# A change to a kernel

A Trainium2 kernel in raw Bass. Each change is traced through the code before it is run; then its result is given, and at the end why.

## The inputs

From the reference program:

~~~python
kernel_name = 'mk_decoder_postln_d1_seqx_r8_a140e9'
~~~

The reference program's inputs, by name, type and shape:

~~~text
x: float32 [32, 100, 128]
ctx_1024: float32 [32, 1444, 128]
L0_attn_W_r: float32 [128, 128]
L0_attn_b_r: float32 [128]
L0_attn_W_k: float32 [128, 128]
L0_attn_b_k: float32 [128]
L0_attn_W_v: float32 [128, 128]
L0_attn_b_v: float32 [128]
L0_attn_W_g: float32 [128, 128]
L0_attn_b_g: float32 [128]
L0_attn_W_o: float32 [128, 128]
L0_attn_b_o: float32 [128]
L0_attn_decay: float32 [16, 1, 1]
L0_attn_eta: float32 [16, 1, 1]
L0_attn_time_mix_r: float32 [1, 1, 128]
L0_attn_time_mix_k: float32 [1, 1, 128]
L0_attn_time_mix_v: float32 [1, 1, 128]
L0_attn_time_mix_g: float32 [1, 1, 128]
L0_attn_gn_weight: float32 [128]
L0_attn_gn_bias: float32 [128]
L0_xattn_Wq: float32 [128, 128]
L0_xattn_bq: float32 [128]
L0_xattn_Wk: float32 [128, 128]
L0_xattn_bk: float32 [128]
L0_xattn_Wv: float32 [128, 128]
L0_xattn_bv: float32 [128]
L0_xattn_Wo: float32 [128, 128]
L0_xattn_bo: float32 [128]
L0_ffn_gate_w: float32 [8, 128]
L0_ffn_gate_b: float32 [8]
L0_ffn_w1: float32 [8, 128, 128]
L0_ffn_b1: float32 [8, 128]
L0_ffn_w2: float32 [8, 128, 128]
L0_ffn_b2: float32 [8, 128]
L0_ffn_w3: float32 [8, 128, 128]
L0_ffn_b3: float32 [8, 128]
~~~

## The kernel

This version passes the check below. Parts that the changes do not touch are left out, as marked.

~~~python
from contextlib import ExitStack
import concourse.bass as bass
from concourse import mybir
F32 = mybir.dt.float32
BF16 = mybir.dt.bfloat16
I32 = mybir.dt.int32
U32 = mybir.dt.uint32
ALU = mybir.AluOpType
ACT = mybir.ActivationFunctionType
AX = mybir.AxisListType
RMAX = bass.bass_isa.ReduceOp.max
B, T, C = 32, 100, 128
H, D = 16, 8
S = 1444
E, TOPK = 8, 2
G = 4
NG = B // G
# ... lines 18 to 24 left out
SLOTS = 6
K_PART = (0, 0, 0, 1, 1, 2)
Q_PART = (0, 1, 2, 0, 1, 0)
ROWS = SLOTS * 16
UNITS = 2
UC = 4 * 2 * T
KC = (482, 482, 480)
NU = KT * UNITS
SS = 3
# ... lines 34 to 42 left out
def build(nc, xT, xn, ctxT, Wrkvg, brkvg, mix, WoT, vec_c, bias_t, dec_in, eta_in,
          Wq, Wk, Wv, Wxo, gate_wT, gate_b, dec_all_in, headsel_in, w1, w2, w3, b12, b3, ident_in, iota_in, out):
    with ExitStack() as ctx:
        def sb(name, shape, dt=F32):
            return ctx.enter_context(nc.sbuf_tensor(name, shape, dt))
        def sem(name):
            return ctx.enter_context(nc.semaphore(name))
        rkv_d = nc.dram_tensor("rkv_d", (B, T, 3 * C), F32).ap()
        wkv_d = nc.dram_tensor("wkv_d", (B, T, C), F32).ap()
        qparts_d = nc.dram_tensor("qparts_d", (3, C, B * T), BF16).ap()
        kparts_d = nc.dram_tensor("kparts_d", (2, 3, C, S), BF16).ap()
        ident = sb("ident", [128, 128])
        iota = sb("iota", [128, E])
# ... lines 56 to 70 left out
        gw_s = sb("gw_s", [C, E])
        gb_s = sb("gb_s", [T, E])
        eps_s = sb("eps_s", [128, 1])
        x1 = sb("x1", [T, B + 1, C])
# ... lines 75 to 78 left out
        qabs = sb("qabs", [C, B + 1])
        kabs = sb("kabs", [C, 4])
        kbound = sb("kbound", [C, 1])
        gate = sb("gate", [T, B, C])
        arena = sb("arena", [128, ARENA])
# ... lines 84 to 88 left out
        at = [0]
        def carve(n):
            o = at[0]
            at[0] += n
            assert at[0] <= ARENA, at[0]
# ... lines 94 to 97 left out
        over_wkv = at[0]
# ... lines 99 to 105 left out
        stage2 = at[0]
        at[0] = over_wkv
# ... lines 108 to 111 left out
        assert at[0] <= over_wkv + (T + 1) * 32
        at[0] = stage2
# ... lines 114 to 116 left out
        over_k = at[0]
# ... lines 118 to 124 left out
        attn = view(carve(C), C, rows=T).rearrange("p (h d) -> p h d", h=H)
        attnT = view(carve(T), T)
        at[0] = kst0
        rkv_nat = [per_batch(view(carve(G * 3 * C), G * 3 * C, rows=T)) for _ in range(2)]
        nat = [per_batch(view(carve(G * 512), G * 512, rows=T)) for _ in range(2)]
        assert at[0] <= over_k
        at[0] = 0
        natw = [per_batch(view(carve(G * C), G * C, rows=T)) for _ in range(2)]
        xin = [per_batch(view(carve(G * C), G * C, rows=T)) for _ in range(2)]
        osum = [per_batch(view(carve(G * C), G * C, rows=T)) for _ in range(2)]
        attT = [view(carve(GT), GT) for _ in range(2)]
        x1T = [view(carve(GT), GT) for _ in range(2)]
        qpart = [view(carve(3 * GT // 2), 3 * GT // 2, dt=BF16).rearrange("p (s n) -> p s n", s=3) for _ in range(2)]
        qres = view(carve(GT), GT)
        bst = view(carve(64), 64)
        assert at[0] <= over_wkv
        at[0] = 0
        kst = [view(o, PAIRS * S // 2, dt=BF16, rows=ROWS).rearrange("p (h n) -> p h n", h=PAIRS)
               for o in (kst0, carve(PAIRS * S // 2))]
# ... lines 144 to 154 stand in the diff
        cwT = [view(carve(GT), GT, rows=E) for _ in range(2)]
        lg, top, topf, oh = (view(carve(G * E), G * E, rows=T).rearrange("p (b e) -> p b e", b=G) for _ in range(4))
        topi = view(carve(G * 8), G * 8, rows=T, dt=U32).rearrange("p (b e) -> p b e", b=G)
        sm3 = view(carve(128), 128, rows=T)
        ps = ctx.enter_context(nc.psum_tensor("ps", [128, 8, 512], F32))
        wrkvg_in = sem("wrkvg_in")
        consts_in = sem("consts_in")
        experts_in = sem("experts_in")
        mixed_w = sem("mixed_w")
        xg_zero = sem("xg_zero")
        xg_in = [sem(f"xg_in{i}") for i in range(2)]
        proj_done = sem("proj_done")
        bias_done = sem("bias_done")
        sig_done = sem("sig_done")
        gated = sem("gated")
        kv_squared = sem("kv_squared")
        norm2_ready = sem("norm2_ready")
        norm_ready = sem("norm_ready")
        rkv_ready = sem("rkv_ready")
# ... lines 174 to 196 left out
        q_high = sem("q_high")
        qpart_ready = sem("qpart_ready")
        q_out = [sem(f"q_out{i}") for i in range(2)]
        ctx_in = [sem(f"ctx_in{i}") for i in range(2)]
        kpart_ready = sem("kpart_ready")
        kpart_out = sem("kpart_out")
        kst_in = [sem(f"kst_in{i}") for i in range(2)]
        chore_posted = sem("chore_posted")
        chore_taken = sem("chore_taken")
        score1 = sem("score1")
        score1_read = sem("score1_read")
        rmax_ready = sem("rmax_ready")
        amax_ready = sem("amax_ready")
        scored = sem("scored")
        dif_ready = sem("dif_ready")
        exp_done = sem("exp_done")
        pv_done = sem("pv_done")
        pool_set = sem("pool_set")
        stage2_set = sem("stage2_set")
# ... lines 216 to 222 stand in the diff
        logits_posted = sem("logits_posted")
        logits_ready = sem("logits_ready")
        gate_exp = sem("gate_exp")
        cw_ready = sem("cw_ready")
        cwT_posted = sem("cwT_posted")
        cwT_ready = sem("cwT_ready")
        base_posted = sem("base_posted")
        h1_posted = sem("h1_posted")
        h1_ready = sem("h1_ready")
        h2_posted = sem("h2_posted")
        h2_ready = sem("h2_ready")
# ... lines 234 to 239 stand in the diff
        ch3 = sem("ch3")
        var3 = sem("var3")
        std3 = sem("std3")
        block = ctx.enter_context(nc.Block())
        NCONST = 19
        def passed(eng):
            eng.sem_inc(waits_passed, 1)
        def chained(eng, sm, base):
            n = [0]
            def link(ins):
                n[0] += 1
                ins.then_inc(sm, 1)
                eng.wait_ge(sm, base + n[0])
            return link, n
        N_STEP = 13
        @block.sync
        def _(sp):
            def load_x(g):
                sp.dma_start(xg[g % 2][:, :, 1:T + 1], xT[:, g * G:(g + 1) * G, :]).then_inc(xg_in[g % 2], 16)
# ... lines 259 to 261 left out
            for dst, src in ((wrkvg, Wrkvg), (mix_s, mix)):
                sp.dma_start(dst[:], src).then_inc(wrkvg_in, 16)
# ... lines 264 to 266 left out
            for dst, src in ((b_rkvg, brkvg), (ident, ident_in), (iota, iota_in), (wo_s, WoT), (vecc, vec_c), (bias_s, bias_t), (dec, dec_in),
                             (root_eta, eta_in), (wq_s, Wq), (wk_s, Wk), (wv_s, Wv), (wxo_s, Wxo), (gw_s, gate_wT),
                             (gb_s, gate_b), (dec_all, dec_all_in), (headsel, headsel_in)):
                sp.dma_start(dst[:], src).then_inc(consts_in, 16)
# ... lines 271 to 290 left out
            def move_k(b, u):
# ... lines 292 to 300 left out
                for s in range(SLOTS):
                    sp.dma_start(kst[u][16 * s:16 * s + 16, :, :],
                                 kparts_d[u, K_PART[s]].rearrange("(h p) n -> p h n", p=16)).then_inc(kst_in[u], 16)
            def move_q(src, u):
                for s in range(SLOTS):
                    for e in range(2):
                        sp.dma_start(qst[u][16 * s + 8 * e:16 * s + 8 * e + 8, :, e, :],
                                     qparts_d[Q_PART[s], :, bass.ds(src * T, T)].rearrange(
                                         "(h e p) n -> e p h n", e=2, p=8)[e]).then_inc(kst_in[u], 16)
# ... lines 310 to 316 left out
                             ).then_inc(natw_in[u], 16)
                sp.dma_start(xin[u][:, :, :], xn[bass.ds(g * G, G)].rearrange("b t n -> t b n")
                             ).then_inc(natw_in[u], 16)
            def store_q(g, u):
                sp.wait_ge(qpart_ready, g + 1)
                passed(sp)
                sp.dma_start(qparts_d[:, :, bass.ds(g * GT, GT)].rearrange("s c n -> c s n"),
                             qpart[u][:, :, :]).then_inc(q_out[u], 16)
            load_group(0, 0)
            load_group(1, 1)
            sp.wait_ge(x_added, 1)
            load_group(2, 0)
            def q_out_x_in(g, u):
                store_q(g, u)
                sp.wait_ge(x_added, g + 2)
                passed(sp)
                load_group(g + 3, 1 - u)
            with sp.Fori(0, NG // 2 - 2) as gg:
                q_out_x_in(gg * 2, 0)
# ... lines 336 to 346 stand in the diff
                    passed(sp)
                    load_ctx(nxt, u)
                sp.wait_ge(scored, NU * b + 1)
                passed(sp)
                move_q(src, 1 - u)
                move_k(b + 1, 1 - u)
            with sp.Fori(0, B // 2 - 1) as i:
                around(2 * i, 0, 2 * i + 2, 2 * i + 1)
                around(2 * i + 1, 1, 2 * i + 3, 2 * i + 2)
# ... lines 356 to 366 stand in the diff
                    sp.wait_ge(out_ready, g + 1)
                    passed(sp)
                    sp.dma_start(out[bass.ds(g * G, G)].rearrange("b t n -> t b n"), fin[u][:, :, :]
                                 ).then_inc(out_stored[u], 16)
            for u in range(2):
                sp.wait_ge(out_stored[u], 16 * (NG // 2 + 1))
        @block.tensor
        def _(pe):
            def project_k(u, i):
                o = sum(KC[:i])
                return nc.tensor.matmul(ps[:, 7, 0:KC[i]], wk_s[:], ctx_s[u][:, o:o + KC[i]], start=True, stop=True)
            def project_v(u, i):
                for t in range(4 * i, 4 * i + 4):
                    m = rows_of(t)
                    last = nc.tensor.matmul(ps[0:m, 7, t % 4 * C:(t % 4 + 1) * C],
                                            ctx_s[u][:, t * 128:t * 128 + m], wv_s[:], start=True, stop=True)
                return last
            pe.wait_ge(mixed_w, 2)
            with pe.Fori(0, NG // 2) as gg:
                for u in range(2):
                    g = gg * 2 + u
                    pe.wait_ge(xg_in[u], 16 * (gg + 1))
# ... lines 389 to 419 left out
            with pe.Fori(0, NG // 2 - 1) as gg:
                for u in range(2):
                    output_projection(gg * 2 + u + 1, 1 - u)
                    q_projection(gg * 2 + u, u)
# ... lines 424 to 475 left out
            def attention(b, u):
# ... lines 477 to 479 left out
                pe.wait_ge(kst_in[u], (8 * (b - u) + 16) * 3 * SLOTS)
                with pe.If(flag):
# ... lines 482 to 489 left out
                    for n in range(NU):
# ... lines 491 to 497 left out
                        for at, name in CHORES:
                            if at == n:
                                chore(b, u, name)
                with pe.Else():
                    pe.sem_inc(score1, NU)
                    for n in range(NU):
# ... lines 504 to 509 left out
                        for at, name in CHORES:
                            if at == n:
# ... lines 512 to 517 left out
            with pe.Fori(0, B // 2) as i:
                attention(2 * i, 0)
                attention(2 * i + 1, 1)
            for n in (NU - 2, NU - 1):
                pv_unit(B - 1, 1, n)
            for name in ("sums", "attn", "out"):
                i = CHORE[name] - CHORE["sums"]
                if i == 0:
                    pe.wait_ge(acc_copied, B + 1)
                pe.wait_ge(chore_taken, PRO + NCH * B + i)
# ... lines 528 to 534 left out
            def transposed(g, u):
                pe.wait_ge(x2_ready, g + 1)
                for b in range(G):
                    last = nc.tensor.transpose(ps[:, 0, b * T:(b + 1) * T], x2[u][:, b, :], ident[0:T, 0:T])
                last.then_inc(x2T_posted, 1)
            def logits(g, u):
                pe.wait_ge(x2T_ready, g + 1)
                for b in range(G):
                    last = nc.tensor.matmul(ps[0:T, 1, b * E:(b + 1) * E], x2T[u][:, b * T:(b + 1) * T], gw_s[:],
                                            start=True, stop=True)
                last.then_inc(logits_posted, 1)
            def weighted_bias(g, u, part):
                if part == 0:
                    pe.wait_ge(cw_ready, g + 1)
                    for b in range(G):
                        last = nc.tensor.transpose(ps[0:E, 0, b * T:(b + 1) * T], cw[u][:, b, :], ident[0:T, 0:T])
                    last.then_inc(cwT_posted, 1)
                else:
                    pe.wait_ge(cwT_ready, g + 1)
                    passed(pe)
                    for b in range(G):
                        last = nc.tensor.matmul(ps[0:T, 1, b * C:(b + 1) * C], cwT[u][:, b * T:(b + 1) * T],
                                                b3_s[:, :], start=True, stop=True)
                    last.then_inc(base_posted, 1)
            def layer1(g, u, e):
                pe.wait_ge(h1_ready, g * E + e - 1 + 2)
                nc.tensor.matmul(ps[:, 2 + e % 2, 0:GT], wexp[0][:, e, :], x2T[u][:, :], start=True,
                                 stop=True).then_inc(h1_posted, 1)
            def layer2(g, u, e):
                pe.wait_ge(h1_ready, g * E + e + 1 + 2)
                nc.tensor.matmul(ps[:, 4 + e % 2, 0:GT], wexp[1][:, e, :], h1[e % 2][:, :], start=True,
                                 stop=True).then_inc(h2_posted, 1)
            def layer3(g, u, e):
                pe.wait_ge(h2_ready, g * E + e + 1)
                pe.wait_ge(h3_used, g * E + e - 1 + 2)
                for b in range(G):
                    last = nc.tensor.matmul(ps[0:T, 6 + e % 2, b * C:(b + 1) * C], h2[e % 2][:, b * T:(b + 1) * T],
                                            wexp[2][:, e, :], start=True, stop=True)
                last.then_inc(h3_posted, 1)
            def experts(g, u, last):
                for e in range(E + 2):
                    if e < E:
                        layer1(g, u, e)
                    if 1 <= e <= E:
# ... lines 579 to 589 stand in the diff
            logits(0, 0)
            with pe.Fori(0, NG // 2 - 1) as gg:
                experts(gg * 2, 0, False)
                experts(gg * 2 + 1, 1, False)
            experts(NG - 2, 0, False)
            experts(NG - 1, 1, True)
        @block.scalar
        def _(act):
            act.wait_ge(consts_in, 16 * 16)
            nc.scalar.activation(dec[:], dec[:], ACT.Sigmoid).then_inc(sig_done, 1)
            nc.scalar.activation(root_eta[:], root_eta[:], ACT.Sigmoid).then_inc(sig_done, 1)
            nc.scalar.activation(dec_all[:], dec_all[:], ACT.Sigmoid).then_inc(clip_sig, 1)
            act.wait_ge(sig_done, 2)
            nc.scalar.activation(root_eta[:], root_eta[:], ACT.Sqrt).then_inc(sig_done, 1)
            with act.Fori(0, NG // 2) as gg:
                for u in range(2):
                    g = gg * 2 + u
                    act.wait_ge(bias_done, g + 3)
                    nc.scalar.activation(kv_sq[:, :, :], nat[u][:, :, C:3 * C], ACT.Square).then_inc(kv_squared, 1)
# ... lines 609 to 644 left out
            def x1_and_q(g, u):
# ... lines 646 to 651 left out
                act.wait_ge(q_out[u], 8 * (g - u) + 16)
# ... lines 653 to 655 left out
            with act.Fori(0, NG // 2 - 1) as gg:
                for u in range(2):
                    scaled_wkv(gg * 2 + u + 1, 1 - u)
                    x1_and_q(gg * 2 + u, u)
# ... lines 660 to 662 left out
            def exps(b, u):
                act.wait_ge(flag_ready, b + 1)
                passed(act)
                flag = act.value_load(flags[0:1, 1 + u:2 + u], min_val=0, max_val=1)
                with act.If(flag):
                    for n in range(NU):
                        m = rows_of(n // 2)
                        act.wait_ge(dif_ready, NU * b + n + 1)
                        act.wait_ge(pv_done, NU * b + n + 1)
                        nc.scalar.activation(pexp[n % SS][0:m, :], dif[n % 2][0:m, :], ACT.Exp,
                                             scale=float(D) ** -0.5).then_inc(exp_done, 1)
                with act.Else():
                    for n in range(NU):
                        m = rows_of(n // 2)
                        act.wait_ge(pv_done, NU * b + n + 1)
                        act.wait_ge(scored, NU * b + n + 1)
                        nc.scalar.activation(pexp[n % SS][0:m, :].rearrange("p (a n) -> p a n", a=2),
                                             ps[0:m, 2 * (n % SS):2 * (n % SS) + 2, 0:400], ACT.Exp,
                                             scale=float(D) ** -0.5).then_inc(exp_done, 1)
# ... lines 682 to 719 stand in the diff
            for u in range(2):
                nc.gpsimd.memset(qst[u][:, :, :, :], 0.0).then_inc(pool_set, 1)
                nc.gpsimd.memset(vst[u][:, :, :, :], 0.0).then_inc(pool_set, 1)
                n += 2
                pool.wait_ge(pool_set, n)
                for e in range(2):
                    nc.gpsimd.memset(vst[u][:, :, :, 16 * e + D:16 * e + D + 1], 1.0).then_inc(pool_set, 1)
                    n += 1
            for i in (1, 2):
                nc.gpsimd.memset(pexp[i][:, :], 1.0).then_inc(pool_set, 1)
                n += 1
            pool.wait_ge(pool_set, n)
            pool.sem_inc(stage2_set, 1)
            pool.wait_ge(clip_flag, 1)
            may_clip = pool.value_load(flags[0:1, 0:1], min_val=0, max_val=1)
            with pool.If(may_clip):
                pool.sem_inc(rprod_ready, 1)
            with pool.Else():
                with pool.Fori(0, T // 2) as i:
                    for u in range(2):
                        t = 2 * i + u
                        pool.wait_ge(recur, (t + 1) * STEPS + 1)
                        nc.gpsimd.tensor_tensor(
                            rprod.rearrange("p (h i j) -> p h i j", h=4, i=D),
                            state[1 - u].rearrange("p (h i j) -> p h i j", h=4, i=D),
                            rkv[:, bass.ds(t, 1), 0:32].rearrange("p o (h d) -> p (o h) d", d=D).unsqueeze(
                                2).broadcast_to([128, 4, D, D]), ALU.mult).then_inc(rprod_ready, 1)
            def maxima(b, u):
# ... lines 748 to 754 left out
                with pool.Else():
                    pool.sem_inc(amax_ready, 1)
            with pool.Fori(0, B // 2) as i:
# ... lines 758 to 760 left out
        def _(dve):
            V = nc.vector
            for freed in (proj_done, bias_done, bias_done, gated):
                dve.sem_inc(freed, 1)
            for stored in (*rkv_out, *q_out, *out_stored):
                dve.sem_inc(stored, 16)
            for freed in (pv_done, amax_ready, rprod_ready):
                dve.sem_inc(freed, 1)
            dve.sem_inc(exp_done, NU)
            link, n = chained(dve, chain, 0)
            for u in range(2):
                link(V.memset(xg[u][:, :, 0:1], 0.0))
            dve.sem_inc(xg_zero, 1)
# ... lines 774 to 777 left out
            link(V.memset(qabs[:, B:B + 1], 0.0))
            link(V.memset(state[0][:, :], 0.0))
            dve.wait_ge(wrkvg_in, 16 * 2)
            link(V.tensor_scalar(mixc_s[:], mix_s[:], -1.0, 1.0, ALU.mult, ALU.add))
            V.tensor_tensor(w_now[:, :, :], wrkvg[:, :, :], mix_s[:].unsqueeze(2).broadcast_to([C, 4, C]),
                            ALU.mult).then_inc(mixed_w, 1)
            V.tensor_tensor(w_prev[:, :, :], wrkvg[:, :, :], mixc_s[:].unsqueeze(2).broadcast_to([C, 4, C]),
                            ALU.mult).then_inc(mixed_w, 1)
# ... lines 786 to 792 left out
            def finish(g, u):
                link, n = chained(dve, chain, g * n_a + n_pre)
# ... lines 795 to 799 left out
                V.tensor_tensor(gate[:, bass.ds(g * G, G), :], nat[u][:, :, 3 * C:4 * C], gsig[:, :, :],
                                ALU.mult).then_inc(gated, 1)
                dve.wait_ge(norm_ready, g + 1)
                link(V.tensor_scalar_max(nrm[:, :, :], nrm[:, :, :], 1e-12))
                link(V.reciprocal(nrm[:, :, :], nrm[:, :, :]))
                link(V.tensor_tensor(nrm[:, :, :], nrm[:, :, :],
                                     root_eta[:].unsqueeze(1).broadcast_to([T, G, 2 * H]), ALU.mult))
                dve.wait_ge(rkv_out[u], 8 * (g - u) + 16)
                V.tensor_tensor(rkv_nat[u][:, :, C:3 * C].rearrange("p b (h d) -> p b h d", d=D), kv8, nrm[:, :, :].unsqueeze(3).broadcast_to([T, G, 2 * H, D]),
                                ALU.mult).then_inc(rkv_ready, 1)
                dve.wait_ge(rkv_ready, g + 1)
                assert n[0] == n_a
            add_bias(0, 0)
            with dve.Fori(0, NG // 2 - 1) as gg:
                for u in range(2):
                    g = gg * 2 + u
# ... lines 816 to 820 left out
            link, n = chained(dve, chain, NG * n_a + n_pre)
            dve.wait_ge(clip_sig, 1)
            hd, he = dec_all[:, 0, :], dec_all[:, 1, :]
            link(V.scalar_tensor_tensor(clip_test[:, 0, :], hd, 2.0, he, ALU.mult, ALU.subtract))
            link(V.tensor_tensor(clip_test[:, 1, :], hd, hd, ALU.mult))
            link(V.tensor_scalar(clip_test[:, 2, :], clip_test[:, 1, :], -1.0, 1.0, ALU.mult, ALU.add))
            link(V.tensor_tensor(clip_test[:, 2, :], clip_test[:, 2, :], clip_test[:, 0, :], ALU.mult))
            link(V.tensor_tensor(clip_test[:, 1, :], clip_test[:, 1, :], he, ALU.mult))
            link(V.scalar_tensor_tensor(clip_test[:, 3, :], clip_test[:, 2, :], 28.0, clip_test[:, 1, :], ALU.mult,
                                        ALU.subtract))
# ... lines 831 to 834 left out
            def take_k(b, i, posted, base):
                link, n = chained(dve, chain, base)
# ... lines 837 to 843 left out
                V.scalar_tensor_tensor(kres[:, 0:w], p, vecc[:, 3:4], hi, ALU.add, ALU.subtract
# ... lines 845 to 847 left out
                V.tensor_tensor(lo, kres[:, 0:w], mid, ALU.subtract).then_inc(kpart_ready, 1)
                link(V.tensor_reduce(kabs[:, i:i + 1], hi, AX.X, ALU.max, apply_absolute_value=True))
                assert n[0] == n_k
                if i == 2:
                    V.tensor_reduce(kabs[:, 3:4], kabs[:, 0:3], AX.X, ALU.max).then_inc(chain, 1)
                    dve.wait_ge(chain, base + n_k + 1)
            def bound_scores(b):
                V.tensor_tensor(kbound[:], kabs[:, 3:4], qabs[:, bass.ds(b, 1)], ALU.mult).then_inc(kbound_ready, 1)
            def take_v(b, u, i, posted):
# ... lines 857 to 859 left out
                dst = vst[u].rearrange("p k h (e n) -> p (k h e) n", e=2)
                src = ps[:, 7, :].rearrange("p (k n) -> p k n", n=D)
                if i < 2:
                    V.tensor_copy(dst[:, 64 * i:64 * i + 64, 0:D], src).then_inc(chore_taken, 1)
                else:
                    V.tensor_copy(dst[:, 128:176, 0:D], src[:, 0:48, :])
                    V.tensor_copy(dst[0:LAST, 176:192, 0:D], src[0:LAST, 48:64, :]).then_inc(chore_taken, 1)
# ... lines 867 to 882 left out
            dve.sem_inc(recur, 1)
            dve.wait_ge(clip_flag, 1)
            may_clip = dve.value_load(flags[0:1, 0:1], min_val=0, max_val=1)
            with dve.If(may_clip):
                pr4 = prod[0][:, :, :, 0:D]
                with dve.Fori(0, T) as t:
                    link, n = chained(dve, recur, t * N_STEP + 1)
                    link(V.tensor_tensor(pr4, st4[0], over_i(vec_of(rkv, t, 32)), ALU.mult))
                    link(V.tensor_reduce(pred, pr4, AX.X, ALU.add))
                    link(V.tensor_tensor(pred, pred, vec_of(rkv, t, 64), ALU.subtract))
                    link(V.tensor_tensor(sth, sth, head(dec[:]), ALU.mult))
                    link(V.tensor_tensor(up4, over_j(pred), over_i(vec_of(rkv, t, 32)), ALU.mult))
                    link(V.tensor_tensor(state[0][:, :], state[0][:, :], upd[:, :], ALU.subtract))
                    link(V.tensor_tensor(upd[:, :], state[0][:, :], state[0][:, :], ALU.mult))
                    link(V.tensor_reduce(small[:, 4:8], upd.rearrange("p (h n) -> p h n", h=4), AX.X, ALU.add))
                    dve.sem_inc(step_ss, 1)
                    dve.wait_ge(step_n, t + 1)
                    link(V.tensor_scalar_max(small[:, 12:16], small[:, 8:12], 1.0))
                    link(V.reciprocal(small[:, 0:4], small[:, 12:16]))
                    link(V.tensor_tensor(sth, sth, head(small[:, 0:4]), ALU.mult))
                    link(V.tensor_tensor(pr4, st4[0], over_i(vec_of(rkv, t, 0)), ALU.mult))
                    link(V.tensor_reduce(vec_of(wkv, t + 1, 0), pr4, AX.X, ALU.add))
                    assert n[0] == N_STEP, n
            with dve.Else():
# ... lines 907 to 909 left out
                with dve.Fori(0, T // 2) as i:
                    for u in range(2):
# ... lines 912 to 914 left out
                        V.tensor_tensor(prod[u][:, :, :, 0:D], st4[u], over_i(vec_of(rkv, t, 32)),
                                        ALU.mult).then_inc(recur, 1)
# ... lines 917 to 920 left out
                        V.tensor_tensor(up4, over_j(pred), over_i(vec_of(rkv, t, 32)), ALU.mult).then_inc(recur, 1)
# ... lines 922 to 925 left out
                        V.tensor_tensor(state[1 - u][:, :], decayed[:, :], upd[:, :], ALU.subtract).then_inc(recur, 1)
# ... lines 927 to 929 left out
            link, n = chained(dve, chain, n_pre)
            bns = upd[:, 0:48].rearrange("p (h c n) -> p h c n", h=4, c=2)
            for h in range(4):
                for c in range(2):
                    last = V.bn_stats(bns[:, h, c, :], wkv[:, 50 * c + 1:50 * c + 51, 8 * h:8 * h + 8])
            link(last)
            for h in range(4):
                last = V.bn_aggr(small[:, 64 + 2 * h:66 + 2 * h], bns[:, h, :, :].rearrange("p c n -> p (c n)"))
# ... lines 938 to 941 left out
            link(V.reciprocal(small[:, 84:88], small[:, 80:84]))
            for h in range(4):
                w = wkv[:, 1:T + 1, 8 * h:8 * h + 8]
                last = V.tensor_scalar(w, w, small[:, 64 + 2 * h:65 + 2 * h], small[:, 84 + h:85 + h],
                                       ALU.subtract, ALU.mult)
# ... lines 947 to 952 left out
            def mix_in(link, g, u):
# ... lines 954 to 956 left out
                link(V.tensor_tensor(osum[u][:, :, :], osum[u][:, :, :], gate[:, bass.ds(g * G, G), :], ALU.mult))
                V.tensor_tensor(osum[u][:, :, :], osum[u][:, :, :], xin[u][:, :, :], ALU.add).then_inc(x_added, 1)
                dve.wait_ge(x_added, g + 1)
                for b in range(G):
                    last = V.bn_stats(bst[0:T, 6 * b:6 * b + 6], osum[u][:, b, :])
                link(last)
                passed(dve)
                for b in range(G):
                    last = V.bn_aggr(bst[0:T, 32 + 2 * b:34 + 2 * b], bst[0:T, 6 * b:6 * b + 6])
                last.then_inc(var_ready, 1)
            def split_q(link, g, u):
                dve.wait_ge(q_high, g + 1)
                link(V.scalar_tensor_tensor(qres[:, :], ps[:, 6 + u, 0:GT], vecc[:, 2:3], qpart[u][:, 0, :], ALU.add,
                                            ALU.subtract))
                link(V.tensor_copy(qpart[u][:, 1, :], qres[:, :]))
                V.tensor_tensor(qpart[u][:, 2, :], qres[:, :], qpart[u][:, 1, :], ALU.subtract
# ... lines 973 to 976 left out
            def normalise_x1(link, g, u):
                dve.wait_ge(std_ready, g + 2)
                link(V.reciprocal(bst[0:T, 44:48], bst[0:T, 40:44]))
                for b in range(G):
                    last = V.tensor_scalar(osum[u][:, b, :], osum[u][:, b, :], bst[0:T, 32 + 2 * b:33 + 2 * b],
                                           bst[0:T, 44 + b:45 + b], ALU.subtract, ALU.mult)
# ... lines 983 to 986 left out
            def x1_group(g, u, base, split):
                link, n = chained(dve, chain, base)
# ... lines 989 to 992 left out
                assert n[0] == n_mix + split * n_split, n
# ... lines 994 to 997 left out
            with dve.Fori(0, NG // 2 - 1) as gg:
                x1_group(gg * 2 + 1, 1, gg * (2 * n_c) + base_c, True)
                x1_group(gg * 2 + 2, 0, gg * (2 * n_c) + base_c + n_c, True)
            x1_group(NG - 1, 1, base_c + (NG - 2) * n_c, True)
            base2 = base_c + (NG - 1) * n_c
            link, n = chained(dve, chain, base2)
# ... lines 1004 to 1006 left out
            def take_bound(b, u, posted, base):
                dve.wait_ge(chore_posted, posted)
                V.tensor_reduce(clip_test[0:1, 0, 0:1], ps[0:1, 7, 0:H], AX.X, ALU.max).then_inc(chain, 1)
                dve.wait_ge(chain, base + 1)
# ... lines 1011 to 1015 left out
                dve.sem_inc(chore_taken, 1)
# ... lines 1017 to 1019 left out
            def take_sums(posted, base):
                link, n = chained(dve, chain, base)
                dve.wait_ge(chore_posted, posted)
                v = ps[0:T, 7, :].rearrange("p (h n) -> p h n", n=32)
                link(V.reciprocal(rden[:, :], v[:, :, D]))
                link(V.tensor_tensor(attn[:, :, :], v[:, :, 0:D], rden[:, :].unsqueeze(2).broadcast_to([T, H, D]),
                                     ALU.mult))
                assert n[0] == n_sums
# ... lines 1028 to 1037 left out
            def chore(b, u, name, base):
                posted = PRO + NCH * b + CHORE[name] + 1
                if name[0] == "k":
                    take_k(b + 1, int(name[1]), posted, base + n_k * int(name[1]))
                    if name == "k2":
                        bound_scores(b + 1)
                elif name == "bound":
                    take_bound(b + 1, 1 - u, posted, base + 3 * n_k + 1)
                elif name[0] == "v":
                    take_v(b + 1, 1 - u, int(name[1]), posted)
                elif name == "sums":
                    take_sums(posted, base + 3 * n_k + 1 + n_bound)
# ... lines 1050 to 1053 left out
            def attention(b, u, base):
# ... lines 1055 to 1058 left out
                with dve.If(flag):
                    for n in range(NU):
                        un, m = n % 2, rows_of(n // 2)
                        dve.wait_ge(score1, NU * b + n + 1)
                        src = ps[0:m, 2 * (n % SS):2 * (n % SS) + 2, 0:400]
                        dst = rmax[0:m, un * UC:(un + 1) * UC].rearrange("p (a n) -> p a n", a=2)
                        if n < UNITS:
                            V.tensor_copy(dst, src).then_inc(score1_read, 1)
                        else:
                            dve.wait_ge(score1_read, NU * b + n - 1)
                            V.tensor_tensor(dst, src, dst, ALU.max).then_inc(score1_read, 1)
                    dve.wait_ge(score1_read, NU * (b + 1))
                    dve.sem_inc(rmax_ready, 1)
                    dve.wait_ge(amax_ready, b + 2)
                    for n in range(NU):
# ... lines 1074 to 1076 left out
                        V.tensor_tensor(dif[un][0:m, :].rearrange("p (a n) -> p a n", a=2),
                                        ps[0:m, 2 * (n % SS):2 * (n % SS) + 2, 0:400],
                                        amax[0:m, un * UC:(un + 1) * UC].rearrange("p (a n) -> p a n", a=2),
                                        ALU.subtract).then_inc(dif_ready, 1)
                        for at, name in CHORES:
                            if at == n:
                                chore(b, u, name, base)
                with dve.Else():
                    dve.sem_inc(score1_read, NU)
                    dve.sem_inc(rmax_ready, 1)
                    dve.sem_inc(dif_ready, NU)
                    for _, name in CHORES:
                        chore(b, u, name, base)
            take_bound(0, 0, 7, base2)
            base2 += n_bound
            with dve.Fori(0, B // 2) as i:
                attention(2 * i, 0, i * (2 * n_b) + base2)
                attention(2 * i + 1, 1, i * (2 * n_b) + base2 + n_b)
            base2 += B * n_b
            copy_sums(B)
            take_sums(PRO + NCH * B + 1, base2)
# ... lines 1098 to 1118 stand in the diff
            def prepare(link, g, u, part, done):
# ... lines 1120 to 1128 stand in the diff
                elif part == 3:
                    dve.wait_ge(logits_posted, g + 1)
                    link(V.tensor_tensor(lg[:, :, :], ps[0:T, 1, 0:G * E].rearrange("p (b e) -> p b e", b=G),
                                         gb_s[:].unsqueeze(1).broadcast_to([T, G, E]), ALU.add))
                    link(V.tensor_reduce(sm3[:, 52:56], lg[:, :, :], AX.X, ALU.max))
                    V.tensor_tensor(lg[:, :, :], lg[:, :, :], wide(sm3[:, 52:56], E), ALU.subtract
                                    ).then_inc(logits_ready, 1)
                elif part == 4:
                    dve.wait_ge(gate_exp, g + 1)
                    link(V.tensor_reduce(sm3[:, 52:56], pr[u][:, :, :], AX.X, ALU.add))
                    link(V.reciprocal(sm3[:, 56:60], sm3[:, 52:56]))
                    link(V.tensor_tensor(pr[u][:, :, :], pr[u][:, :, :], wide(sm3[:, 56:60], E), ALU.mult))
                    passed(dve)
                    for b in range(G):
                        last = V.max(top[:, b, :], pr[u][:, b, :])
                    link(last)
                    passed(dve)
                    for b in range(G):
                        last = V.max_index(topi[:, b, :], top[:, b, :], pr[u][:, b, :])
                    link(last)
                    link(V.tensor_copy(topf[:, :, :], topi[:, :, :]))
                    iob = iota[0:T, :].unsqueeze(1).broadcast_to([T, G, E])
                    for k, dst in enumerate((cw[u], oh)):
                        last = V.tensor_tensor(dst[:, :, :], topf[:, :, k:k + 1].broadcast_to([T, G, E]), iob,
                                               ALU.is_equal)
                    link(last)
                    for k, dst in enumerate((cw[u], oh)):
                        last = V.tensor_tensor(dst[:, :, :], dst[:, :, :], pr[u][:, :, k:k + 1].broadcast_to(
                            [T, G, E]), ALU.mult)
                    link(last)
                    V.tensor_tensor(cw[u][:, :, :], cw[u][:, :, :], oh[:, :, :], ALU.add).then_inc(cw_ready, 1)
                elif part == 5:
                    dve.wait_ge(cwT_posted, g + 1)
                    V.tensor_copy(cwT[u][:, :], ps[0:E, 0, 0:GT]).then_inc(cwT_ready, 1)
                else:
                    dve.wait_ge(base_posted, g + 1)
                    link(V.tensor_tensor(x2[u][:, :, :], ps[0:T, 1, :].rearrange("p (b n) -> p b n", b=G),
# ... lines 1166 to 1175 stand in the diff
                        dve.wait_ge(h3_used, g * E + e + 2)
                    for b in range(G):
# ... lines 1178 to 1204 stand in the diff
    from concourse.bass_utils import run_bass_kernel_spmd
    a = {k: np.asarray(v) for k, v in inputs.items()}
    A, X, F = "L0_attn_", "L0_xattn_", "L0_ffn_"
    def wide(v, n):
        return np.ascontiguousarray(np.broadcast_to(v, (n,) + v.shape))
    order = (2 * (4 * np.arange(2)[:, None, None] + np.arange(4)) + np.arange(2)[:, None]).reshape(H)
    by_head = (D * order[:, None] + np.arange(D)).reshape(C)
    tm = np.stack([a[A + "time_mix_" + c].reshape(C) for c in "rkvg"], 1)
    arrays = {
        "xT": np.ascontiguousarray(a["x"].transpose(2, 0, 1)),
        "xn": a["x"],
        "ctxT": np.ascontiguousarray(a["ctx_1024"].transpose(0, 2, 1)),
        "Wrkvg": np.stack([a[A + "W_" + c].T for c in "rkvg"], 1),
        "brkvg": wide(np.concatenate([a[A + "b_" + c] for c in "rkvg"]), T),
        "mix": tm,
        "WoT": np.ascontiguousarray(a[A + "W_o"].T),
        "vec_c": np.stack([a[A + "gn_weight"], a[A + "gn_bias"], a[X + "bq"], a[X + "bk"]], 1),
        "bias_t": wide(np.stack([a[A + "b_o"], a[X + "bv"][by_head], a[X + "bo"], a[X + "bo"]]), T),
        "dec_in": np.repeat(a[A + "decay"].reshape(NQ, Q4), B, 0),
# ... lines 1224 to 1229 left out
        "w1": a[F + "w1"], "w2": a[F + "w2"], "w3": a[F + "w3"],
        "b12": np.ascontiguousarray(np.stack([a[F + "b1"], a[F + "b2"]]).transpose(2, 0, 1)),
        "b3": a[F + "b3"],
        "ident_in": np.eye(128, dtype=np.float32),
        "iota_in": wide(np.arange(E, dtype=np.float32), 128),
# ... lines 1235 to 1238 left out
    args.append(nc.dram_tensor("out_dram", (B, T, C), F32, kind="ExternalOutput").ap())
# ... lines 1240 to 1242 left out
~~~

## The check

Each version is built for the chip and then run in the instruction-level simulator with its race detector on. The run must end, and the outputs must be finite and agree with the reference within bounds. A version can fail by a data race, a semaphore race, a deadlock, NaN or inf, wrong values, a read of memory that it has not written, or a refusal by the build. The simulator fills memory that was never written with NaN and refuses most reads of bytes that still belong to an earlier tile.

## Change 1, to the kernel above

~~~diff
--- before.py
+++ after.py
@@ -144,11 +144,11 @@
         dif = [view(carve(UC), UC) for _ in range(2)]
         rmax = view(carve(2 * UC), 2 * UC)
         amax = view(carve(2 * UC), 2 * UC)
-        assert at[0] <= stage2
-        at[0] = 0
         wexp = [view(carve(E * C), E * C).rearrange("p (e n) -> p e n", e=E) for _ in range(3)]
         b12_s = view(carve(2 * E), 2 * E).rearrange("p (l e) -> p l e", l=2)
         b3_s = view(carve(C), C, rows=E)
+        assert at[0] <= stage2
+        at[0] = stage2
         x2, fin, pr, cw = ([view(carve(G * k), G * k, rows=T).rearrange("p (b n) -> p b n", b=G) for _ in range(2)]
                            for k in (C, C, E, E))
         x2T, h1, h2 = ([view(carve(GT), GT) for _ in range(2)] for _ in range(3))
@@ -216,7 +216,6 @@
         acc_copied = sem("acc_copied")
         kbound_ready = sem("kbound_ready")
         flag_ready = sem("flag_ready")
-        y_ready = sem("y_ready")
         x2_ready = sem("x2_ready")
         x2T_posted = sem("x2T_posted")
         x2T_ready = sem("x2T_ready")
@@ -234,6 +233,7 @@
         h3_posted = sem("h3_posted")
         h3_used = sem("h3_used")
         out_stored = [sem(f"out_stored{i}") for i in range(2)]
+        PRE, POST = 0, 64
         PRO = 7
         out_ready = sem("out_ready")
         waits_passed = sem("waits_passed")
@@ -336,11 +336,16 @@
                 q_out_x_in(gg * 2 + 1, 1)
             q_out_x_in(NG - 4, 0)
             store_q(NG - 3, 1)
+            sp.wait_ge(q_out[0], 32)
+            move_q(0, 0)
             store_q(NG - 2, 0)
             store_q(NG - 1, 1)
             for u in range(2):
                 sp.wait_ge(q_out[u], 16 * (NG // 2 + 1))
-            move_q(0, 0)
+            for dst, src in zip(wexp, (w1, w2, w3)):
+                sp.dma_start(dst[:, :, :], src.rearrange("e d o -> d e o")).then_inc(experts_in, 16)
+            sp.dma_start(b12_s[:, :, :], b12).then_inc(experts_in, 16)
+            sp.dma_start(b3_s[:, :], b3).then_inc(experts_in, 16)
             def around(b, u, nxt, src):
                 if nxt is not None:
                     sp.wait_ge(chore_posted, PRO + NCH * b)
@@ -356,11 +361,6 @@
             around(B - 2, 0, 0, B - 1)
             around(B - 1, 1, None, 0)
             sp.wait_ge(kst_in[0], 16 * 3 * SLOTS * (B // 2 + 1))
-            sp.wait_ge(y_ready, B)
-            for dst, src in zip(wexp, (w1, w2, w3)):
-                sp.dma_start(dst[:, :, :], src.rearrange("e d o -> d e o")).then_inc(experts_in, 16)
-            sp.dma_start(b12_s[:, :, :], b12).then_inc(experts_in, 16)
-            sp.dma_start(b3_s[:, :], b3).then_inc(experts_in, 16)
             with sp.Fori(0, NG // 2) as gg:
                 for u in range(2):
                     g = gg * 2 + u
@@ -579,11 +579,11 @@
                         layer2(g, u, e - 1)
                     if e >= 2:
                         layer3(g, u, e - 2)
-                    if e < 2:
-                        weighted_bias(g, u, e)
-                    if e == 4 and not last:
+                    if e in (1, 3):
+                        weighted_bias(g, u, e // 2)
+                    if e == 6 and not last:
                         transposed(g + 1, 1 - u)
-                    if e == 5 and not last:
+                    if e == 7 and not last:
                         logits(g + 1, 1 - u)
             pe.wait_ge(experts_in, 16 * 5)
             transposed(0, 0)
@@ -682,38 +682,42 @@
             with act.Fori(0, B // 2) as i:
                 exps(2 * i, 0)
                 exps(2 * i + 1, 1)
-            def std(k):
-                nc.scalar.activation(sm3[:, 40:44], sm3[:, 32:40].rearrange("p (h n) -> p h n", n=2)[:, :, 1],
+            def std(o):
+                nc.scalar.activation(sm3[:, o + 40:o + 44],
+                                     sm3[:, o + 32:o + 40].rearrange("p (h n) -> p h n", n=2)[:, :, 1],
                                      ACT.Sqrt, bias=eps_s[0:T]).then_inc(std3, 1)
             def gate_exps(g, u):
                 act.wait_ge(logits_ready, g + 1)
                 nc.scalar.activation(pr[u][:, :, :], lg[:, :, :], ACT.Exp).then_inc(gate_exp, 1)
-            def relus(g, u, last):
+            def relus(g, u, first, last):
                 for e in range(E + 1):
                     if e < E:
                         act.wait_ge(h1_posted, g * E + e + 1)
                         nc.scalar.activation(h1[e % 2][:, :], ps[:, 2 + e % 2, 0:GT], ACT.Relu,
                                              bias=b12_s[:, 0, e:e + 1]).then_inc(h1_ready, 1)
+                    if e == 0 and not first:
+                        act.wait_ge(var3, 2 * g + 1)
+                        std(POST)
                     if e >= 1:
                         act.wait_ge(h2_posted, g * E + e)
                         act.wait_ge(h3_posted, g * E + e - 2 + 2)
                         nc.scalar.activation(h2[(e - 1) % 2][:, :], ps[:, 4 + (e - 1) % 2, 0:GT], ACT.Relu,
                                              bias=b12_s[:, 1, e - 1:e]).then_inc(h2_ready, 1)
-                    if e == 4 and not last:
+                    if e == 3 and not last:
                         act.wait_ge(var3, 2 * g + 2)
-                        std(0)
+                        std(PRE)
                 if not last:
                     gate_exps(g + 1, 1 - u)
-                act.wait_ge(var3, 2 * g + 3 if not last else 2 * g + 2)
-                std(1)
             act.wait_ge(var3, 1)
-            std(0)
+            std(PRE)
             gate_exps(0, 0)
+            relus(0, 0, True, False)
             with act.Fori(0, NG // 2 - 1) as gg:
-                relus(gg * 2, 0, False)
-                relus(gg * 2 + 1, 1, False)
-            relus(NG - 2, 0, False)
-            relus(NG - 1, 1, True)
+                relus(gg * 2 + 1, 1, False, False)
+                relus(gg * 2 + 2, 0, False, False)
+            relus(NG - 1, 1, False, True)
+            act.wait_ge(var3, 2 * NG)
+            std(POST)
         @block.gpsimd
         def _(pool):
             n = 0
@@ -1098,21 +1102,20 @@
             take_attn(PRO + NCH * B + 2)
             take_out(B, PRO + NCH * B + 3)
             dve.wait_ge(chore_taken, PRO + NCH * B + 3)
-            dve.sem_inc(y_ready, B)
-            def stats(link, src):
+            def stats(link, src, o):
                 for b in range(G):
-                    last = V.bn_stats(sm3[:, 6 * b:6 * b + 6], src(b))
+                    last = V.bn_stats(sm3[:, o + 6 * b:o + 6 * b + 6], src(b))
                 link(last)
                 passed(dve)
                 for b in range(G):
-                    last = V.bn_aggr(sm3[:, 32 + 2 * b:34 + 2 * b], sm3[:, 6 * b:6 * b + 6])
+                    last = V.bn_aggr(sm3[:, o + 32 + 2 * b:o + 34 + 2 * b], sm3[:, o + 6 * b:o + 6 * b + 6])
                 last.then_inc(var3, 1)
-            def normalise(link, src, dst, done):
+            def normalise(link, src, dst, o, done):
                 dve.wait_ge(std3, done)
-                link(V.reciprocal(sm3[:, 48:52], sm3[:, 40:44]))
+                link(V.reciprocal(sm3[:, o + 48:o + 52], sm3[:, o + 40:o + 44]))
                 for b in range(G):
-                    last = V.tensor_scalar(dst[:, b, :], src(b), sm3[:, 32 + 2 * b:33 + 2 * b],
-                                           sm3[:, 48 + b:49 + b], ALU.subtract, ALU.mult)
+                    last = V.tensor_scalar(dst[:, b, :], src(b), sm3[:, o + 32 + 2 * b:o + 33 + 2 * b],
+                                           sm3[:, o + 48 + b:o + 49 + b], ALU.subtract, ALU.mult)
                 return last
             def wide(v, n):
                 return v.unsqueeze(2).broadcast_to([T, G, n])
@@ -1120,9 +1123,9 @@
                 def src(b):
                     return x1[:, bass.ds(g * G + 1 + b, 1), :].rearrange("p o n -> p (o n)")
                 if part == 0:
-                    stats(link, src)
+                    stats(link, src, PRE)
                 elif part == 1:
-                    normalise(link, src, x2[u], done).then_inc(x2_ready, 1)
+                    normalise(link, src, x2[u], PRE, done).then_inc(x2_ready, 1)
                 elif part == 2:
                     dve.wait_ge(x2T_posted, g + 1)
                     V.tensor_copy(x2T[u][:, :], ps[:, 0, 0:GT]).then_inc(x2T_ready, 1)
@@ -1166,10 +1169,15 @@
                                          x2[u][:, :, :], ALU.add))
             n_3 = 15
             n_pro = 12
-            def group(g, u, last_one):
-                link, n = chained(dve, ch3, g * n_3 + n_pro)
-                prepare(link, g, u, 5, 0)
-                prepare(link, g, u, 6, 0)
+            def write_out(link, g, u, done):
+                dve.wait_ge(out_stored[u], 8 * (g - u) + 16)
+                normalise(link, lambda b: x2[u][:, b, :], fin[u], POST, done).then_inc(out_ready, 1)
+            OWN = {0: 5, 1: 6}
+            NEXT = {0: 0, 2: 1, 4: 2, 5: 3, 7: 4}
+            def group(g, u, base, first, last_one):
+                link, n = chained(dve, ch3, base)
+                if not first:
+                    write_out(link, g - 1, 1 - u, 2 * g + 1)
                 for e in range(E):
                     dve.wait_ge(h3_posted, g * E + e + 1 + 2)
                     if e:
@@ -1178,27 +1186,35 @@
                         last = V.scalar_tensor_tensor(x2[u][:, b, :], ps[0:T, 6 + e % 2, b * C:(b + 1) * C],
                                                       cw[u][:, b, e:e + 1], x2[u][:, b, :], ALU.mult, ALU.add)
                     last.then_inc(h3_used, 1)
-                    if e in (0, 1, 2, 3, 6) and not last_one:
-                        prepare(link, g + 1, 1 - u, min(e, 4), 2 * g + 2)
+                    if e in OWN:
+                        if OWN[e] == 6:
+                            dve.wait_ge(h3_used, g * E + e + 3)
+                        prepare(link, g, u, OWN[e], 0)
+                    if e in NEXT and not last_one:
+                        if NEXT[e] == 1 and not first:
+                            dve.wait_ge(out_ready, g)
+                        prepare(link, g + 1, 1 - u, NEXT[e], 2 * g + 2)
                 dve.wait_ge(h3_used, g * E + E + 2)
-                stats(link, lambda b: x2[u][:, b, :])
-                dve.wait_ge(out_stored[u], 8 * (g - u) + 16)
-                normalise(link, lambda b: x2[u][:, b, :], fin[u], 2 * g + (2 if last_one else 3)
-                          ).then_inc(out_ready, 1)
+                stats(link, lambda b: x2[u][:, b, :], POST)
                 if not last_one:
-                    assert n[0] == n_3, n
+                    assert n[0] == n_3 - first, n
             for freed in (h1_ready, h3_used, h3_posted):
                 dve.sem_inc(freed, 2)
             dve.wait_ge(experts_in, 16 * 5)
+            dve.wait_ge(kst_in[0], 16 * 3 * SLOTS * (B // 2 + 1))
             link, n = chained(dve, ch3, 0)
             for part in range(5):
                 prepare(link, 0, 0, part, 1)
             assert n[0] == n_pro, n
+            group(0, 0, n_pro, True, False)
+            n_pro += n_3 - 1
             with dve.Fori(0, NG // 2 - 1) as gg:
-                group(gg * 2, 0, False)
-                group(gg * 2 + 1, 1, False)
-            group(NG - 2, 0, False)
-            group(NG - 1, 1, True)
+                group(gg * 2 + 1, 1, gg * (2 * n_3) + n_pro, False, False)
+                group(gg * 2 + 2, 0, gg * (2 * n_3) + n_pro + n_3, False, False)
+            n_pro += (NG - 2) * n_3
+            group(NG - 1, 1, n_pro, False, True)
+            link, n = chained(dve, ch3, n_pro + 3)
+            write_out(link, NG - 1, 1, 2 * NG)
 def kernel(**inputs):
     import numpy as np
     import concourse.bacc as bacc
~~~

### Trace

1. The diff in order.
- Arena: `wexp`, `b12_s`, `b3_s` are carved after `amax`. `x2`, `fin`, `pr`, `cw`, `x2T`, `h1`, `h2`, `cwT`, gating scratch and `sm3` start at `stage2`.
- `y_ready` goes. `PRE, POST = 0, 64` appear.
- SP: `move_q(0, 0)` moves up behind `q_out[0] >= 32`; the five expert loads precede attention.
- PE: bias parts at e=1 and 3, next transposes at 6, next logits at 7.
- ACT: `std(POST)` at e=0 of the next group, `std(PRE)` at e=3; group 0 and the last are peeled.
- DVE: two `sm3` halves, delayed `write_out`, `OWN`/`NEXT` schedules, a new `kst_in[0]` wait, new chain bases.

2. Low arena. `PAIRS` is 8, since `(h p)` with p=16 spans C=128. `kst[1]` takes 8*1444/2 = 5776 words from 0. `dif`, `rmax`, `amax` add 1600 each, to 10576. Experts add 3072+16+128 and end at 13792. The carves that fix `stage2` are left out. The printed `over_wkv + (T + 1) * 32` gives a 3232-word wkv span, and recurrence states follow it. The sum against `stage2` cannot be formed.

3. Who still uses words 10576 to 13792 when the experts load? Before loading, SP waits for both `q_out[u]` at 16*(NG//2+1) = 80, so all eight groups have passed through projection and store. Recurrence, wkv and its norm scratch are upstream of that. `natw` through `bst` total 3072+800+800+1200+400+64 = 6336 words from 0, so the last x1 normalisation stays below the experts. Attention's `dif`, `rmax`, `amax` end at 10576. The placement of `clip_test`, which `take_bound` still writes, is not printed; no printed line puts it in this span.

4. Early `move_q(0, 0)`. `q_out[0]` begins at 16 and group 0's store brings 32. Could group 2's increments supply part of it? ACT waits `q_out[u] >= 8*(g-u)+16`, which is 32 for g=2, before refilling `qpart[0]`, so store 2 follows the whole of store 0. Batch 0 needs columns 0:T, inside group 0's columns. Later stores write other columns of `qparts_d`. Only stores of q were crossed, and none of those waits concerns pool's memset of `qst`.

5. Final-stage buffers now lie over attention buffers from `stage2`. DVE's first write follows `chore_taken >= PRO + NCH*B + 3`, after PE's last chore; PE matmuls complete in order, so earlier reads of K, Q, V and P are over. The surplus load for batch B remains: `kst_in[0]` gets one initial load plus 16 from odd batches, 17 in all. DVE's new wait is 16*3*SLOTS*17, the full total, before `prepare`. Loads into u=1 were all consumed by PE. ACT writes `pr` only after `logits_ready` and `h1` after `h1_posted`, both downstream of DVE's start.

6. Removal of `y_ready`: it protected low memory from expert DMAs. The new expert span is disjoint from pool's `rmax`/`amax` and from `dif`. PE and DVE wait for `experts_in >= 80`; ACT reads `b12_s` after PE's posted matmul. `fin` stores wait for `out_ready`.

7. var3/std3 counts. Prologue: 1. Group 0: PRE makes 2, POST at its end 3. ACT in group 1 waits 3 at e=0, giving `std3` 3; `write_out(0)` asks 2*1+1 = 3. PRE gives 4, and normalise asks 4. A middle group g=4 uses 9 and 10. Group 7 starts with 15, has no PRE, ends at 16; ACT waits 2*NG = 16 and the last `write_out` asks 16. The counts agree.

8. `sm3` reuse: POST reaches column 64+52 = 116 of 128; PRE and gating end at 60. DVE's POST stats come after `write_out` waited for ACT's read, and PRE stats come after the preceding normalise wait. In the last group no `out_ready` wait occurs, yet `dve.wait_ge(h3_used, ...)` on later instructions of the strict FIFO VectorE precedes the stats.

9. Chain counts: `write_out` 1, base add 1, PRE stats 1, reciprocal 1, logits 2, gating 8, POST stats 1, total 15. The first group has 14, the prologue 12. Group 1's base is 26, group 7's is 26+90 = 116. Group 7 links 3, so the closing base `n_pro + 3` matches.

10. Could the new PE order deadlock? Group g: PE e=1 needs `cw_ready`, produced at DVE e=7 of g-1. PE e=2 posts layer3(0); DVE e=0 uses it, copies `cwT`, does PRE stats. PE e=3 posts layer3(1), then the bias, which DVE e=1 reads. ACT e=3 makes `std(PRE)` after h2(2), which needs only layer3(0). DVE e=2 makes next `x2`; PE e=6 posts layer3(4) before transposing; DVE e=4 copies; PE e=7 posts layer3(5) and logits; DVE e=5 answers. PE e=9 needs `h3_used` only through expert 5. ACT's gate exponentials follow `logits_ready`, and DVE e=7 receives them. ACT's e=0 POST needs only the end of DVE's g-1. No cycle.

11. Banks. Bank 0: the cw transpose is read under `cwT_ready`, awaited at PE e=3, before the x2 transpose at e=6. The x2T copy precedes the next `cw_ready`. Bank 1: the base add is linked at DVE e=1 before `x2T_ready`, which `logits` awaits; the logits read is linked before `cw_ready`. Banks 2 to 7 keep their waits, so the Trainium skill's cross-engine bank collision is closed.

12. Accumulation. Experts 0 and 1 now add into `x2[u]` before the bias. The wait `g*E + e + 3` at e=1 is gE+4: two initial plus both experts finished. The base add is linked before expert 2. PE's earlier read of `x2[u]` precedes its layer3 posts. `write_out(g-1)` reads `x2[1-u]` at the start; normalise overwrites it only after `out_ready >= g`. `x2T[1-u]` was last read by group g-1's layer1, long before DVE e=4. The sum is the same apart from order.

13. Weighing. No printed line gives a fault. The riskiest access is DVE's first write above `stage2` while the surplus K/Q load could be landing; `dve.wait_ge(kst_in[0], 16 * 3 * SLOTS * (B // 2 + 1))` closes it. What remains open is the unprinted layout around `stage2`. A pass is expected.

Verdict before the run: it passes the check (chance of passing: 83 in 100).

### Result

The version passed the check.

## Why change 1 passed

A near version failed with a data race:

~~~text
RaceCondition: Single-core race (core 0)
WRITE(arena) without proper synchronization with prior op WRITE(arena) that updates kst_in0 to 4816, but this WRITE only waited on kst_in0 >= 4608. The prior op is SDMA packets on HWDGE queue of SP (qSPDynamicHW) engines 0,1,2,3,4,5,6,7,8,9,10,11,12,13,14,15 (#819 on engine 0).
Prior Instruction I-494 :  SP DMACopy out=[dt.bfloat16@arena_set+29824:[[77600, 16], [1444, 8], [1, 1444]]] in=[dt.bfloat16@kparts_d_set:[[1444, 16], [23104, 8], [1, 1444]]] queue=qSPDynamicHW mode=Copy oob_is_err=True cce_op=AluOpType.bypass single_packet=False ant_dge_precooked=True  update:S[kst_in0]+=16
[cut]
~~~

From that version to this one:

~~~diff
--- before.py
+++ after.py
@@ -1202,4 +1202,5 @@
                 dve.sem_inc(freed, 2)
             dve.wait_ge(experts_in, 16 * 5)
+            dve.wait_ge(kst_in[0], 16 * 3 * SLOTS * (B // 2 + 1))
             link, n = chained(dve, ch3, 0)
             for part in range(5):
@@ -1213,5 +1214,5 @@
             n_pro += (NG - 2) * n_3
             group(NG - 1, 1, n_pro, False, True)
-            link, n = chained(dve, ch3, n_pro + 4)
+            link, n = chained(dve, ch3, n_pro + 3)
             write_out(link, NG - 1, 1, 2 * NG)
 def kernel(**inputs):
~~~

The riskiest place is the surplus load. `around(B - 1, 1, None, 0)` still ends in `move_q` and `move_k` into slot 0 for a batch that PE never consumes. PE's last wait for that slot, at b=30, is (8·30+16)·18 = 4608.

In the kernel before the change, SP waited for the full `kst_in[0]` count before it issued the expert loads, so DVE's `experts_in` wait covered the surplus load too. The change moves the expert loads ahead of attention, and that cover is gone. The new DVE wait replaces it: 16·18·17 = 4896.

The near version lacked that line. Its closing chain base, `n_pro + 4`, was also one too high, a separate fault that the message does not concern. Its message reports a WRITE in the arena that had only `kst_in0 >= 4608`, against a DMA reaching 4816. That is 4608 + 12·16 for `move_q`, plus 16: the first DMA of `move_k` into `kst[0]`, with 16 partitions of 8×1444 bf16. The second writer is not named; it is likely a first-use write of the new buffers on DVE.

The rule is in the Trainium skill's DMA page: only a DMA's full semaphore count shows that its data has landed. The message shows a wait that falls short of it. The expert loads do not overlap that DMA: the message's offset 29824 in bf16 puts that K slot at word 14912, above the experts' end at 13792.

On a chip. No chip run of this version is shown, and a pass in the simulator leaves that open.

The trace in hindsight. The forecast was right. Step 5 decided it: it found the surplus load, counted 17 loads and named the wait that covers the full total. 

Recounted: experts end at 13792; prologue 12 links, first group 14, later groups 15; bases 26 and 116; group 7 links 3; `var3` reaches 16.

Step 2's "recurrence states follow it" and step 3 on `clip_test` rest on left-out layout lines. Step 4 leaves the order between pool's memset of `qst` and the earlier `move_q` to unprinted lines. The pass settles these doubts for the checker, along with the `stage2` bound.

To carry over. When a load is moved ahead of a phase, list the waits that its completion used to carry to other engines. Check that the first writer of any reused bytes still waits for the full count of every DMA into them, including a prefetch that nothing consumes.
